# A change to a kernel

A Trainium2 kernel in raw Bass. Each change is traced through the code before it is run; then its result is given, and at the end why.

## The inputs

From the reference program:

~~~python
kernel_name = 'mk_seq_postln_d2_jaxref_r8_7576e4'
~~~

The reference program's inputs, by name, type and shape:

~~~text
L0_attn_x: float32 [2, 1024, 128]
L0_attn_W_K: float32 [16, 64, 128]
L0_attn_W_Q: float32 [16, 64, 128]
L0_attn_W_V: float32 [16, 64, 128]
L0_attn_W_O: float32 [128, 1024]
L0_ffn_W_r: float32 [128, 128]
L0_ffn_W_k: float32 [128, 128]
L0_ffn_W_v: float32 [128, 128]
L0_ffn_mu_r: float32 [128]
L0_ffn_mu_k: float32 [128]
L1_attn_bv_q: float32 [16, 8]
L1_attn_bv_k: float32 [16, 8]
L1_attn_bv_v: float32 [16, 8]
L1_ffn_Wr: float32 [128, 8]
L1_ffn_br: float32 [8]
L1_ffn_W1: float32 [8, 128, 128]
L1_ffn_b1: float32 [8, 128]
L1_ffn_W2: float32 [8, 128, 128]
L1_ffn_b2: float32 [8, 128]
~~~

## The kernel

This version passes the check below. Parts that the changes do not touch are left out, as marked.

~~~python
from contextlib import ExitStack
import concourse.bass as bass
from concourse import mybir
ALU = mybir.AluOpType
ACT = mybir.ActivationFunctionType
AX = mybir.AxisListType
F32 = mybir.dt.float32
F32R = mybir.dt.float32r
BF16 = mybir.dt.bfloat16
P = 128
B = 2
T = 1024
NB = T // P
HALF = 512
# ... lines 15 to 34 stand in the diff
        def sem(name):
# ... lines 36 to 50 stand in the diff
        e = [[sb(f"e{h}{n}", [P, T]) for n in range(RING)] for h in range(2)]
# ... lines 52 to 78 stand in the diff
        rec_ready = sem("rec_ready")
        v_scaled_ready = sem("v_scaled_ready")
# ... lines 81 to 395 stand in the diff
EPS = 1e-5
def norm_buffers(sb, sem, name):
    return {"stats": [sb(f"{name}_stats{n}", [P, GB, 6]) for n in range(2)],
            "moments": [sb(f"{name}_moments{n}", [P, GB, 2]) for n in range(2)],
            "std": [sb(f"{name}_std{n}", [P, GB]) for n in range(2)],
            "stats_ready": sem(f"{name}_stats_ready"), "variance_ready": sem(f"{name}_variance_ready"),
            "std_ready": sem(f"{name}_std_ready"), "inverse_ready": sem(f"{name}_inverse_ready")}
def norm_statistics(nc, dve, norm, g, y):
    stats, moments = norm["stats"][g % 2], norm["moments"][g % 2]
    for j in range(GB):
# ... lines 406 to 409 left out
def norm_root(nc, act, norm, g, eps):
    act.wait_ge(norm["variance_ready"], (g + 1) * GB)
    nc.scalar.activation(norm["std"][g % 2][:, :], norm["moments"][g % 2][:, :, 1], ACT.Sqrt,
                         bias=eps).then_inc(norm["std_ready"], 1)
def norm_apply(nc, dve, norm, g, y, out, ready):
# ... lines 415 to 418 left out
    for j in range(GB):
        last = nc.vector.tensor_scalar(out[:, j, :], y[:, j, :], moments[:, j, 0:1], std[:, j:j + 1],
                                       ALU.subtract, ALU.mult)
# ... lines 422 to 424 left out
QUAD = 4
QUADS = B * H1 // QUAD
PARTS = 3
STACK = 96
BLOCK_STEPS = [[0], [1], [2], [3], [4, 5], [6, 7]]
KEY_PIECES = {0: [(0, 0, 512), (512, 512, 512)], 1: [(128, 128, 384), (512, 512, 512)],
              2: [(256, 256, 256), (512, 512, 512)], 3: [(384, 384, 128), (512, 512, 512)],
              4: [(512, 512, 512)], 5: [(128, 640, 384)], 6: [(0, 768, 256)], 7: [(256, 896, 128)]}
SPAN = [(0, 1024), (128, 1024), (256, 1024), (384, 1024), (128, 1024), (0, 384)]
# ... lines 434 to 445 left out
def mix_and_sigmoid_attention(nc, psum, x_rows, wo, w_o_loaded, w_rkv, columns, sign_v, z_t, q_parts, k_parts, y3, acc_read, x3_ready, norm3, experts, last_part):
    with ExitStack() as ctx:
        def sb(name, shape, dt=F32):
            return ctx.enter_context(nc.sbuf_tensor("m_" + name, shape, dt))
        def sem(name):
            return ctx.enter_context(nc.semaphore("m_" + name))
        bank_a = [psum[:, g * HALF:(g + 1) * HALF] for g in range(GROUPS)]
        bank_b = [psum[:, (GROUPS + g) * HALF:(GROUPS + g + 1) * HALF] for g in range(GROUPS)]
        tiles = [psum[:, 2 * n * HALF:2 * (n + 1) * HALF] for n in range(SLOTS)]
# ... lines 455 to 460 left out
        def in_work(width=HALF):
# ... lines 462 to 482 left out
        k_stack = [sb(f"k{n}", [STACK, QUAD, T], BF16) for n in range(2)]
        values = [sb(f"v{n}", [P, NB, QUAD, 32]) for n in range(2)]
        x_loaded = sem("x_loaded")
# ... lines 486 to 497 left out
        v_psum = sem("v_psum")
# ... lines 499 to 503 left out
        high_ready = sem("high_ready")
# ... lines 505 to 508 left out
        parts_stored = [sem(f"parts_stored{b}") for b in range(B)]
# ... lines 510 to 518 left out
        stacked = [sem(f"stacked{n}") for n in range(2)]
        values_ready = sem("values_ready")
        scores_ready = sem("scores_ready")
# ... lines 522 to 528 left out
        ident, from_key_on = experts["consts"][:, P:2 * P], experts["consts"][:, 2 * P:3 * P]
# ... lines 530 to 533 left out
        def first(s):
            return isinstance(s, int) and s == 0
        def rows(g):
# ... lines 537 to 547 left out
        def _(sp):
            sp.dma_start(x1[:, :, :], x_rows).then_inc(x_loaded, 16)
            sp.dma_start(cols[:, 0:4], columns).then_inc(small_loaded, 16)
            sp.dma_start(sv[:, :], sign_v.partition_broadcast(P)).then_inc(small_loaded, 16)
            sp.dma_start(experts["consts"][:, :], experts["consts_dram"]).then_inc(small_loaded, 16)
# ... lines 553 to 561 left out
            def load(s, par):
                for r, q_src, k_src in stack_loads(s):
                    sp.dma_start(q_stack[par][r, :, :], q_src).then_inc(stacked[par], 16)
                    sp.dma_start(k_stack[par][r, :, :], k_src).then_inc(stacked[par], 16)
# ... lines 566 to 580 left out
            def body(s, par):
                sp.wait_ge(scores_ready, (s - 1) * NT)
                load(s, par)
# ... lines 584 to 588 left out
        def _(pool):
# ... lines 590 to 603 left out
        def _(pe):
            def project(g, half):
                for j in range(half * GB // 2, (half + 1) * GB // 2):
                    n = g * GB + j
                    for pair in range(PAIRS):
                        step = n // NB * PAIRS + pair
                        m = pe.matmul(bank_a[g][:, j * P:(j + 1) * P],
                                      z_t[:, step * T + n % NB * P:step * T + (n % NB + 1) * P], wo[:, pair, :],
                                      start=(pair == 0), stop=(pair == PAIRS - 1))
                if half == 1:
                    m.then_inc(out_ready, 1)
# ... lines 615 to 664 left out
            def scores(s, par, at):
                k, j = at // QUAD, at % QUAD
                tile = tiles[at % SLOTS]
                if not (first(s) and at < SLOTS):
                    pe.wait_ge(attn_ready, s * NT + (at - SLOTS + 1))
                for i in BLOCK_STEPS[k]:
                    keys = k_stack[par][:, j, i * P:(i + 1) * P]
                    for col, q0, width in KEY_PIECES[i]:
                        m = pe.matmul(tile[:, col:col + width], keys, q_stack[par][:, j, q0:q0 + width], start=True, stop=True)
                m.then_inc(scores_ready, 1)
            def weigh(s, par, k, piece):
                if k == 0 and piece == 0:
                    pe.wait_ge(values_ready, s + 1)
                if k == 0 and first(s):
                    pe.wait_ge(parts_ready, GROUPS)
                elif k == 0:
                    pe.wait_ge(acc_read[piece], s)
                if piece == 0:
                    pe.wait_ge(masked_ready, s * NT + (k + 1) * QUAD)
                i, (col, q0, width) = [(i, cut) for i in BLOCK_STEPS[k] for cut in KEY_PIECES[i]][piece]
                for j in range(QUAD):
                    m = pe.matmul(acc[32 * j:32 * j + 32, q0:q0 + width], values[par][:, i, j, :],
                                  a[j][k % RING1][:, col:col + width], start=(i == 0), stop=True,
                                  skip_group_check=True)
                if piece == 1:
                    m.then_inc(steps_done, 1)
            def body(s, par):
                if first(s):
                    pe.wait_ge(first_queries, LOADS // 2)
                    pe.wait_ge(first_keys, LOADS // 2)
                else:
                    pe.wait_ge(stacked[par], s * (LOADS // 2) + (LOADS // 2 if par else 0))
                for at in range(NT):
                    scores(s, par, at)
                    for back, k, piece in pieces_at(at):
                        if not (back and first(s)):
                            weigh(s - back, (par + back) % 2, k, piece)
# ... lines 702 to 713 left out
        def _(act):
            def transposed1(g):
                act.wait_ge(x1t_psum, g + 1)
                b, t0 = g // 2, g % 2 * HALF
# ... lines 718 to 721 left out
                for n, c in ((0, OMR), (1, OMK)):
                    nc.scalar.activation(mixed[n][g % 2], x1t[:, b, t0:t0 + HALF], ACT.Identity,
                                         scale=cols[:, c:c + 1]).then_inc(prev_ready, 1)
# ... lines 725 to 759 left out
            def body(s):
                for k in range(NS):
                    for j in range(QUAD):
                        at = k * QUAD + j
                        act.wait_ge(scores_ready, s * NT + (at + 1))
                        if not (first(s) and k < RING1) and j == 0:
                            act.wait_ge(steps_done, s * NS + (k - RING1 + 1))
                        c0, c1 = SPAN[k]
                        nc.scalar.activation(a[j][k % RING1][:, c0:c1], tiles[at % SLOTS][:, c0:c1], ACT.Sigmoid,
                                             scale=4.0 * DH1 ** -0.5).then_inc(attn_ready, 1)
# ... lines 770 to 949 left out
    def sb(name, shape, dt=F32):
        return ctx.enter_context(nc.sbuf_tensor("e_" + name, shape, dt))
    x = {"consts": sb("consts", [P, 3 * P + E1]), "consts_dram": consts,
         "w_router": sb("wr", [P, 32]), "b_router": sb("br", [P, E1]),
         "w1": z_t[:, 14 * T:15 * T], "w2": z_t[:, 15 * T:16 * T].rearrange("p (e d) -> p e d", e=E1), "b1": sb("b1", [P, E1]),
         "b2": sb("b2", [PAD, GB * P]),
         "w1_hi": sb("w1_hi", [P, E1 * P], F32R), "w1_lo": sb("w1_lo", [P, E1 * P], F32R)}
# ... lines 957 to 960 left out
def mixture_of_experts(nc, ctx, psum, experts, z_t, y3, acc_read, x3_ready, norm3, out):
    N = B * NB
    def sb(name, shape, dt=F32):
        return ctx.enter_context(nc.sbuf_tensor("e_" + name, shape, dt))
    def sem(name):
        return ctx.enter_context(nc.semaphore("e_" + name))
# ... lines 967 to 980 left out
    consts_f = experts["consts"]
    ident = consts_f[:, P:2 * P]
# ... lines 983 to 987 left out
    free = iter(range(0, QUAD * RING1 * T, HALF))
    def in_z_t(width=HALF):
# ... lines 990 to 1018 left out
    exp_ready = sem("exp_ready")
# ... lines 1020 to 1051 left out
    def tensor_program(pe):
# ... lines 1053 to 1070 left out
        def places(g):
# ... lines 1072 to 1074 left out
            for back in range(1, GB):
                m = pe.matmul(at[:, back:GB, :], ones[:, :], chosen[g][:, 0:GB - back, :], start=False, stop=True,
                              skip_group_check=True)
            if g >= 1:
                pe.wait_ge(earlier_ready, g)
                m = pe.matmul(at, ones[:, :], earlier[g % 2][:, :].unsqueeze(1).broadcast_to([P, GB, E1]), start=False, stop=True,
                              skip_group_check=True)
# ... lines 1082 to 1090 left out
        def bias(g):
# ... lines 1092 to 1147 left out
    def scalar_program(act):
# ... lines 1149 to 1153 left out
        def exponentials(g):
            act.wait_ge(shifted_ready, g + 1)
            nc.scalar.activation(ex[g % 2][:, :, :], ex[g % 2][:, :, :], ACT.Exp).then_inc(exp_ready, 1)
# ... lines 1157 to 1161 left out
        def turned_weight(g):
# ... lines 1163 to 1165 left out
            nc.scalar.activation(weight_t[g % 2][:, :], weight_bank[g % 2], ACT.Copy).then_inc(weight_t_ready, 1)
        def copied_logits(g):
# ... lines 1168 to 1170 left out
            nc.scalar.activation(logits_t[g % 2][:, :], small_bank[g % 2][:, 0:P], ACT.Copy).then_inc(logits_t_ready, 1)
# ... lines 1172 to 1182 left out
        for step in range(GROUPS * E1):
# ... lines 1184 to 1187 left out
            nc.scalar.activation(hid[step % 2][:, :], hidden_bank[step % 2], ACT.Relu,
                                 bias=b1s[:, x:x + 1]).then_inc(hid_ready, 1)
# ... lines 1190 to 1203 left out
    def vector_program(dve):
        def wide(x):
# ... lines 1206 to 1212 left out
        def choose(g):
            p = g % 2
            dve.wait_ge(logits_psum, g + 1)
            nc.vector.tensor_tensor(logits[p][:, :, :], logits_bank[g % 2],
                                    br[:, :].unsqueeze(1).broadcast_to([P, GB, E1]), ALU.add).then_inc(routed[g], 1)
            dve.wait_ge(routed[g], 1)
            nc.vector.tensor_reduce(top[p][:, :], logits[p][:, :, :], AX.X, ALU.max).then_inc(routed[g], 1)
            dve.wait_ge(routed[g], 2)
            nc.vector.tensor_tensor(ex[p][:, :, :], logits[p][:, :, :], wide(top[p]), ALU.subtract).then_inc(shifted_ready, 1)
            nc.vector.tensor_tensor(tied[p][:, :, :], logits[p][:, :, :], wide(top[p]), ALU.is_equal).then_inc(routed[g], 1)
            dve.wait_ge(routed[g], 3)
            nc.vector.tensor_tensor(tied[p][:, :, :], tied[p][:, :, :],
                                    consts_f[:, 3 * P:3 * P + E1].unsqueeze(1).broadcast_to([P, GB, E1]), ALU.mult).then_inc(routed[g], 1)
            dve.wait_ge(routed[g], 4)
            nc.vector.tensor_reduce(top[p][:, :], tied[p][:, :, :], AX.X, ALU.max).then_inc(routed[g], 1)
            dve.wait_ge(routed[g], 5)
            nc.vector.tensor_tensor(chosen[g][:, :, :], tied[p][:, :, :], wide(top[p]), ALU.is_equal).then_inc(chosen_ready, 1)
        def scale(g):
            p = g % 2
            dve.wait_ge(exp_ready, g + 1)
            nc.vector.tensor_reduce(gate[p][:, :], ex[p][:, :, :], AX.X, ALU.add).then_inc(routed[g], 1)
# ... lines 1234 to 1238 left out
            nc.vector.tensor_tensor(gx[p][:, :, :], x3[:, rows(g), :], gate[p][:, :].unsqueeze(2).broadcast_to([P, GB, P]),
                                    ALU.mult).then_inc(gx_ready, 1)
        def accumulate(g):
# ... lines 1242 to 1245 left out
            nc.vector.tensor_reduce(group_sum[:, :], chosen[g][:, :, :].rearrange("p j e -> p e j"), AX.X,
                                    ALU.add).then_inc(group_summed, 1)
# ... lines 1248 to 1250 left out
            else:
                nc.vector.tensor_tensor(after[:, :], earlier[g % 2][:, :], group_sum[:, :], ALU.add).then_inc(earlier_ready, 1)
        def weigh(g):
            p = g % 2
            dve.wait_ge(places_psum, g + 1)
            nc.vector.tensor_scalar(placed[p][:, :, :], places_bank[g % 2], float(CAPACITY), None,
                                    ALU.is_lt).then_inc(routed[g], 1)
            dve.wait_ge(routed[g], 8)
            nc.vector.tensor_tensor(placed[p][:, :, :], placed[p][:, :, :], chosen[g][:, :, :], ALU.mult).then_inc(routed[g], 1)
            dve.wait_ge(routed[g], 9)
            nc.vector.tensor_tensor(weight[g][:, 0:GB * E1].rearrange("p (j e) -> p j e", j=GB), placed[p][:, :, :],
                                    wide(gate[p]), ALU.mult).then_inc(weight_ready, 1)
        def low_part(g):
            dve.wait_ge(gxt_high, g + 1)
            nc.vector.tensor_tensor(gxt_lo[g % 2][:, :], turned_bank[g % 2], gxt_hi[g % 2][:, :].bitcast(F32),
                                    ALU.subtract).then_inc(gxt_ready, 1)
        def begin(g):
            dve.wait_ge(bias_psum, g + 1)
            nc.vector.tensor_tensor(y[:, rows(g), :], blocks(turned_bank[g % 2]), x3[:, rows(g), :], ALU.add).then_inc(y_ready, 1)
# ... lines 1270 to 1302 left out
        for step in range(GROUPS * E1):
# ... lines 1304 to 1309 left out
            if x == 3 and g + 1 < GROUPS:
                weigh(g + 1)
# ... lines 1312 to 1317 left out
            for n, at in ((2, 2), (3, 9)):
                if step == at + 3:
                    choose(n)
                if step == at + 4:
                    scale(n)
                    if n + 1 < GROUPS:
                        accumulate(n)
        statistics4(GROUPS - 1)
        apply4(GROUPS - 1)
    return {"sync": sync_program, "gpsimd": gpsimd_program, "tensor": tensor_program, "scalar": scalar_program,
            "vector": vector_program}
def build(nc, a, out):
    q_parts = nc.dram_tensor("q_parts", (PARTS, P, B * T), BF16, kind="Internal").ap()
    k_parts = nc.dram_tensor("k_parts", (PARTS, P, B * T), BF16, kind="Internal").ap()
# ... lines 1332 to 1341 stand in the diff
        acc_read = [ctx.enter_context(nc.semaphore(f"acc_read{n}")) for n in range(2)]
        norm3 = norm_buffers(lambda name, shape: ctx.enter_context(nc.sbuf_tensor(name, shape, F32)),
                             lambda name: ctx.enter_context(nc.semaphore(name)), "norm3")
        last_part = mixture_of_experts(nc, ctx, psum, experts, z_t, y3, acc_read, x3_ready, norm3, out)
        mix_and_sigmoid_attention(nc, psum, a["x_rows"], wo, w_o_loaded, a["w_rkv"], a["columns"], a["sign_v"], z_t,
                                  q_parts, k_parts, y3, acc_read, x3_ready, norm3, experts, last_part)
def kernel(**inputs):
    import numpy as np
    import concourse.bacc as bacc
    from concourse.bass_utils import run_bass_kernel_spmd
    x = {name: np.asarray(value) for name, value in inputs.items()}
    def rows(y):
        return y.reshape(-1, P, y.shape[-1]).transpose(1, 0, 2)
    heads = np.stack([x["L0_attn_W_K"], x["L0_attn_W_Q"], x["L0_attn_W_V"]])
    e1 = x["L1_ffn_W1"].shape[0]
    arrays = {
        "x_t": x["L0_attn_x"].transpose(0, 2, 1).reshape(B * P, T),
        "x_rows": rows(x["L0_attn_x"]),
        "w_kq": heads[0:2].reshape(2, PAIRS, P, P).transpose(1, 3, 0, 2).reshape(PAIRS * P, 2 * P),
        "w_v": heads[2].reshape(PAIRS // 2, 2 * P, P).transpose(0, 2, 1).reshape(PAIRS // 2 * P, 2 * P),
        "w_o": x["L0_attn_W_O"].reshape(P, PAIRS, P).transpose(2, 1, 0),
        "w_rkv": np.stack([x["L0_ffn_W_r"].T, x["L0_ffn_W_k"].T, x["L0_ffn_W_v"].T], axis=1),
        "columns": np.stack([x["L0_ffn_mu_r"], x["L0_ffn_mu_k"], x["L1_attn_bv_q"].reshape(-1),
# ... lines 1365 to 1369 left out
        "b1": x["L1_ffn_b1"].T,
        "w2": x["L1_ffn_W2"].transpose(1, 0, 2),
        "b2": x["L1_ffn_b2"],
        "consts": np.concatenate([np.tril(np.ones((P, P))), np.eye(P), np.triu(np.ones((P, P))),
# ... lines 1374 to 1383 left out
~~~

## The check

Each version is built for the chip and then run in the instruction-level simulator with its race detector on. The run must end, and the outputs must be finite and agree with the reference within bounds. A version can fail by a data race, a semaphore race, a deadlock, NaN or inf, wrong values, a read of memory that it has not written, or a refusal by the build. The simulator fills memory that was never written with NaN and refuses most reads of bytes that still belong to an earlier tile.

## Change 1, to the kernel above

~~~diff
--- before.py
+++ after.py
@@ -15,20 +15,38 @@
 PAIRS = 8
 DH0 = 64
 STEPS = B * PAIRS
-TILES = [[(0, 7)], [(1, 7)], [(0, 6)], "k", "q", [(1, 6)], [(0, 5)], [(1, 5)], [(1, 4)], "v", [(1, 3), (1, 2)], [(0, 4)], [(0, 3), (0, 2)], [(0, 1), (0, 0)], [(1, 1), (1, 0)]]
 SLOTS = 3
-SCALE_AT = {2: [(1, 1), (1, 0), (0, 7)], 6: [(0, 6)], 8: [(0, 5)], 12: [(0, 4)], 13: [(0, 3), (0, 2)]}
-WEIGH_AT = {1: [(1, 3)], 2: [(1, 2)], 4: [(1, 1), (1, 0)], 6: [(0, 7)], 8: [(0, 6)], 12: [(0, 5)], 13: [(0, 4)]}
-COPY_AT = 4
-def left_over(table):
-    return [i for k in sorted(table) for back, i in table[k] if back]
-UNITS = [unit for tile in TILES if tile not in ("k", "q", "v") for unit in tile]
-UNIT_AT = {unit: n for n, unit in enumerate(UNITS)}
+RING = 5
+LARGEST = 3e38
+TILES = [(7,), "k", (6,), "q", (5,), (3,), (4,), "v", (2,), (1, 0)]
+INVERT_AT = {2: [(0, 7)], 5: [(0, 6)], 6: [(0, 5)], 8: [(0, 3)], 9: [(0, 4)], 0: [(1, 2)], 1: [(1, 1), (1, 0)]}
+WEIGH_AT = {3: [(0, 7)], 5: [(0, 6)], 7: [(0, 5), (0, 3)], 9: [(0, 4)], 1: [(1, 2), (1, 1), (1, 0)]}
+COPY_AT = 2
+BLOCKS_AT = [i for what in TILES if what not in ("k", "q", "v") for i in what]
+PLACE = {i: n for n, i in enumerate(BLOCKS_AT)}
 PIECES = {7: [(0, 0, 512), (512, 512, 512)], 6: [(0, 0, 512), (512, 512, 384)],
-          5: [(128, 0, 384), (512, 384, 384)], 4: [(256, 0, 256), (512, 256, 384)],
-          3: [(0, 0, 512)], 2: [(512, 0, 384)], 1: [(0, 0, 256)], 0: [(512, 0, 256)]}
-RING = 4
-def softmax_attention(nc, psum, x_t, w_kq, w_v, consts, z_t, k_hi, w_o, w_o_loaded):
+          5: [(128, 0, 384), (512, 384, 384)], 4: [(256, 0, 256), (512, 256, 384)]}
+def has(s, what):
+    return what not in ("k", "q", "v") or s <= (STEPS - 3 if what == "v" else STEPS - 2)
+def slots_of():
+    at, users, free = {}, {}, 0
+    before = {}
+    fills = [(-1, "k"), (-1, "q"), (-2, "v"), (-1, "v")]
+    fills += [(s, what) for s in range(STEPS) for what in TILES if has(s, what)]
+    for fill in fills:
+        wide = 2 if isinstance(fill[1], tuple) and fill[1][0] >= 4 else 1
+        at[fill] = [(free + n) % SLOTS for n in range(wide)]
+        before[fill] = [(users[slot], n) for n, slot in enumerate(at[fill]) if slot in users]
+        for n, slot in enumerate(at[fill]):
+            users[slot] = (fill, n)
+        free += wide
+    return at, before
+SLOT_AT, USED_BEFORE = slots_of()
+def number(s, i, h):
+    return (s * NB + PLACE[i]) * 2 + h
+def place(s, i):
+    return s * NB + PLACE[i]
+def softmax_attention(nc, psum, x_t, w_kq, w_v, tril, z_t, wo, w_o, w_o_loaded):
     with ExitStack() as ctx:
         def sb(name, shape, dt=F32):
             return ctx.enter_context(nc.sbuf_tensor("a0_" + name, shape, dt))
@@ -36,15 +54,14 @@
             return ctx.enter_context(nc.semaphore("a0_" + name))
         tiles = [psum[:, 2 * n * HALF:2 * (n + 1) * HALF] for n in range(SLOTS)]
         z_acc = psum[:, 2 * SLOTS * HALF:]
+        x_raw = [z_t[:, (14 + b) * T:(15 + b) * T] for b in range(B)]
+        w_raw = z_t[:, 12 * T:12 * T + PAIRS * 2 * P]
+        wv_raw = z_t[:, 11 * T:12 * T]
+        tril_raw = z_t[:, 10 * T:10 * T + P]
         x_hi, x_lo = sb("x_hi", [P, B * T], F32R), sb("x_lo", [P, B * T], F32R)
-        w_raw = sb("w", [P, 2 * P])
-        w_hi, w_lo = sb("w_hi", [P, 2 * P], F32R), sb("w_lo", [P, 2 * P], F32R)
-        wv_raw = sb("wv", [P, 2 * P])
-        wv_hi, wv_lo = sb("wv_hi", [P, 2 * P], F32R), sb("wv_lo", [P, 2 * P], F32R)
-        xv_hi, xv_lo = sb("xv_hi", [P, HALF], F32R), sb("xv_lo", [P, HALF], F32R)
-        k_lo, q_hi, q_lo = (sb(n, [P, T], F32R) for n in ("k_lo", "q_hi", "q_lo"))
-        k_stack, qh_stack, ql_stack = ([[sb(f"{s}{n}{h}", [P, T], F32R) for h in range(2)] for n in range(2)]
-                                       for s in ("ks", "qh", "ql"))
+        w_hi, w_lo = sb("w_hi", [P, PAIRS * 2 * P], F32R), sb("w_lo", [P, PAIRS * 2 * P], F32R)
+        wv_hi, wv_lo = sb("wv_hi", [P, T], F32R), sb("wv_lo", [P, T], F32R)
+        k_hi, k_lo, q_hi, q_lo = ([sb(f"{name}{n}", [P, T], F32R) for n in range(2)] for name in ("kh", "kl", "qh", "ql"))
         V_SET = NB * 2 * P
         v_all = sb("v", [P, 2 * V_SET])
         v_scaled = [sb(f"vs{n}", [P, 2, DH0]) for n in range(RING)]
@@ -52,27 +69,22 @@
         row_min = sb("min", [P, 2, NB])
         row_sum = sb("sum", [P, 2, NB])
         row_rec = sb("rec", [P, NB, 2])
-        consts_f = e[0][2][:, 0:2 * P]
-        ident = sb("ident", [P, P], BF16)
-        above = sb("above", [P, P], BF16)
-        consts_loaded = sem("consts_loaded")
-        consts_ready = sem("consts_ready")
+        masks = sb("masks", [P, T], BF16)
+        x_loaded = [sem(f"x_loaded{b}") for b in range(B)]
         w_loaded = sem("w_loaded")
+        w_rest_loaded = sem("w_rest_loaded")
         wv_loaded = sem("wv_loaded")
-        xv_loaded = sem("xv_loaded")
-        x_loaded = [sem(f"x_loaded{b}") for b in range(B)]
+        tril_loaded = sem("tril_loaded")
+        masks_ready = sem("masks_ready")
         x_high_ready = sem("x_high_ready")
         x_low_ready = sem("x_low_ready")
         w_high_ready = sem("w_high_ready")
         w_low_ready = sem("w_low_ready")
-        wv_high_ready = sem("wv_high_ready")
-        wv_low_ready = sem("wv_low_ready")
         kq_psum = sem("kq_psum")
         v_psum = sem("v_psum")
         high_ready = sem("high_ready")
         low_ready = sem("low_ready")
         v_ready = sem("v_ready")
-        stacked = [sem(f"stacked{h}") for h in range(2)]
         scores_ready = sem("scores_ready")
         min_ready = sem("min_ready")
         exp_ready = sem("exp_ready")
@@ -81,315 +93,247 @@
         z_steps = sem("z_steps")
         z_copied = sem("z_copied")
         def ring_free(eng, s, i):
-            if not (isinstance(s, int) and 8 * s + 7 - i < RING):
-                eng.wait_ge(z_steps, s * 8 + (8 - i - RING))
-        def has(s, what):
-            return not isinstance(s, int) or s <= (STEPS - 3 if what == "v" else STEPS - 2)
+            if place(s, i) >= RING:
+                eng.wait_ge(z_steps, place(s, i) - RING + 1)
+        def tile_of(s, what, n=0):
+            return tiles[SLOT_AT[s, what][n]]
+        def scored(s, what, i, h):
+            w = (i + 1) * P
+            if i >= 4:
+                return tile_of(s, what, h)[:, PIECES[i][0][0]:PIECES[i][0][0] + w]
+            col = h * HALF + sum((j + 1) * P for j in what[:what.index(i)])
+            return tile_of(s, what)[:, col:col + w]
         block = ctx.enter_context(nc.Block())
         @block.sync
         def _(sp):
-            x_raw = e[0][0][:, :], e[0][1][:, :]
-            def load_w(n):
-                if not (isinstance(n, int) and n == 0):
-                    sp.wait_ge(w_low_ready, n)
-                sp.dma_start(w_raw[:, :], w_kq[bass.ds(n % PAIRS * P, P), :]).then_inc(w_loaded, 16)
-            def load_wv(n):
-                if not (isinstance(n, int) and n == 0):
-                    sp.wait_ge(wv_low_ready, n)
-                sp.dma_start(wv_raw[:, :], w_v[bass.ds(n // 2 % (PAIRS // 2) * P, P), :]).then_inc(wv_loaded, 16)
-            def load_xv(v):
-                sp.wait_ge(v_psum, v)
-                at = bass.ds(v // PAIRS * T + v % 2 * HALF, HALF)
-                sp.dma_start(xv_hi[:, :].bitcast(F32), x_hi[:, at].bitcast(F32)).then_inc(xv_loaded, 16)
-                sp.dma_start(xv_lo[:, :].bitcast(F32), x_lo[:, at].bitcast(F32)).then_inc(xv_loaded, 16)
-            def stack(n, par):
-                heads = [(h, slice(h * DH0, (h + 1) * DH0)) for h in range(2)]
-                sp.wait_ge(low_ready, n * 2 + 1)
-                for h, rows in heads:
-                    for half, part in ((slice(0, DH0), k_hi), (slice(DH0, P), k_lo)):
-                        sp.dma_start(k_stack[par][h][half, :].bitcast(F32), part[rows, :].bitcast(F32)).then_inc(stacked[h], 16)
-                sp.wait_ge(low_ready, n * 2 + 2)
-                for h, rows in heads:
-                    for half in (slice(0, DH0), slice(DH0, P)):
-                        sp.dma_start(qh_stack[par][h][half, :].bitcast(F32), q_hi[rows, :].bitcast(F32)).then_inc(stacked[h], 16)
-                        sp.dma_start(ql_stack[par][h][half, :].bitcast(F32), q_lo[rows, :].bitcast(F32)).then_inc(stacked[h], 16)
-            def body(s, par):
-                stack(s + 1, 1 - par)
-                load_w(s + 2)
-                if par == 1:
-                    load_wv(s + 3)
-                load_xv(s + 3)
-            load_w(0)
+            pairs = w_kq.rearrange("(n p) c -> p n c", p=P)
+            w_parts = w_raw.rearrange("p (n c) -> p n c", c=2 * P)
+            sp.dma_start(w_parts[:, 0:1, :], pairs[:, 0:1, :]).then_inc(w_loaded, 16)
             sp.dma_start(x_raw[0], x_t[0:P, :]).then_inc(x_loaded[0], 16)
-            load_wv(0)
-            sp.dma_start(consts_f, consts).then_inc(consts_loaded, 16)
+            sp.dma_start(wv_raw.rearrange("p (n c) -> p n c", c=2 * P), w_v.rearrange("(n p) c -> p n c", p=P)).then_inc(wv_loaded, 16)
+            sp.dma_start(tril_raw, tril).then_inc(tril_loaded, 16)
             sp.dma_start(x_raw[1], x_t[P:2 * P, :]).then_inc(x_loaded[1], 16)
-            load_w(1)
-            stack(0, 0)
-            load_wv(2)
-            load_xv(2)
-            body(0, 0)
-            with sp.Fori(0, STEPS // 2 - 2) as u:
-                body(u * 2 + 1, 1)
-                body(u * 2 + 2, 0)
-            stack(STEPS - 2, 0)
-            load_w(STEPS - 1)
-            stack(STEPS - 1, 1)
-            for h in range(2):
-                sp.wait_ge(stacked[h], STEPS * 96)
-            sp.dma_start(k_hi[:, :].bitcast(F32), w_o.rearrange("p n d -> p (n d)")).then_inc(w_o_loaded, 16)
+            sp.dma_start(w_parts[:, 1:, :], pairs[:, 1:, :]).then_inc(w_rest_loaded, 16)
+            sp.dma_start(wo[:, :, :], w_o).then_inc(w_o_loaded, 16)
         @block.tensor
         def _(pe):
             def project(n, what, tile):
-                if what == "k":
-                    pe.wait_ge(w_low_ready, n + 1)
                 c = "kq".index(what)
-                cs = slice(c * P, (c + 1) * P)
+                cs = slice((n % PAIRS * 2 + c) * P, (n % PAIRS * 2 + c + 1) * P)
                 for c0 in (0, HALF):
-                    at = bass.ds(n // PAIRS * T + c0, HALF)
+                    at = slice(n // PAIRS * T + c0, n // PAIRS * T + c0 + HALF)
                     pe.matmul(tile[:, c0:c0 + HALF], w_hi[:, cs], x_hi[:, at], start=True, stop=False)
                     pe.matmul(tile[:, c0:c0 + HALF], w_hi[:, cs], x_lo[:, at], start=False, stop=False)
                     m = pe.matmul(tile[:, c0:c0 + HALF], w_lo[:, cs], x_hi[:, at], start=False, stop=True)
                 m.then_inc(kq_psum, 1)
-            def project_values(v, half, x_parts, tile):
-                pe.wait_ge(wv_low_ready, v + (2 - half))
-                if x_parts is XV:
-                    pe.wait_ge(xv_loaded, v * 32 - 32)
+            def project_values(v, tile):
+                cs = slice(v // 2 % (PAIRS // 2) * 2 * P, (v // 2 % (PAIRS // 2) + 1) * 2 * P)
                 for i in range(NB // 2):
-                    hi, lo = (x[:, i * P:(i + 1) * P] for x in x_parts)
+                    t0 = v // PAIRS * T + (v % 2 * NB // 2 + i) * P
+                    hi, lo = (x[:, t0:t0 + P] for x in (x_hi, x_lo))
                     out = tile[:, i * 2 * P:(i + 1) * 2 * P]
-                    pe.matmul(out, hi, wv_hi[:, :], start=True, stop=False)
-                    pe.matmul(out, hi, wv_lo[:, :], start=False, stop=False)
-                    m = pe.matmul(out, lo, wv_hi[:, :], start=False, stop=True)
+                    pe.matmul(out, hi, wv_hi[:, cs], start=True, stop=False)
+                    pe.matmul(out, hi, wv_lo[:, cs], start=False, stop=False)
+                    m = pe.matmul(out, lo, wv_hi[:, cs], start=False, stop=True)
                 m.then_inc(v_psum, 1)
-            XV = (xv_hi, xv_lo)
-            def scores(par, unit, tile):
-                h, i = unit
-                keys = k_stack[par][h][:, i * P:(i + 1) * P]
-                pieces = PIECES[i]
-                for col, q0, n in pieces:
-                    out = tile[:, col:col + n]
-                    diagonal = (col, q0, n) == pieces[-1]
-                    pe.matmul(out, keys, qh_stack[par][h][:, q0:q0 + n], start=True, stop=False)
-                    if diagonal:
-                        diag = col + i * P - q0
-                        pe.matmul(tile[:, diag:diag + P], ident[:, :], above[:, :], start=False, stop=False,
-                                  skip_group_check=True)
-                    m = pe.matmul(out, keys, ql_stack[par][h][:, q0:q0 + n], start=False, stop=True)
-                m.then_inc(scores_ready, 1)
+            def scores(s, what):
+                par = s % 2
+                for i in what:
+                    keys = slice(i * P, (i + 1) * P)
+                    out = [scored(s, what, i, h) for h in range(2)]
+                    pieces = PIECES[i] if i >= 4 else [(0, 0, (i + 1) * P)]
+                    for n, (col, q0, width) in enumerate(pieces):
+                        cut = slice(col - pieces[0][0], col - pieces[0][0] + width)
+                        for k_part, q_part in ((k_hi, q_hi), (k_hi, q_lo), (k_lo, q_hi)):
+                            for h in range(2):
+                                rows = slice(h * DH0, (h + 1) * DH0)
+                                m = pe.matmul(out[h][:, cut], k_part[par][rows, keys], q_part[par][rows, q0:q0 + width],
+                                              start=(k_part is k_hi and q_part is q_hi), stop=(k_part is k_lo))
+                                if k_part is k_lo and n == len(pieces) - 1:
+                                    m.then_inc(scores_ready, 1)
             def weigh(s, i):
-                pe.wait_ge(v_scaled_ready, s * 8 + (8 - i))
-                if i == NB - 1 and not (isinstance(s, int) and s == 0):
+                pe.wait_ge(v_scaled_ready, place(s, i) + 1)
+                if PLACE[i] == 0 and s > 0:
                     pe.wait_ge(z_copied, s)
-                w = (i + 1) * P
+                w, n = (i + 1) * P, place(s, i) % RING
                 for c0, c1 in ((0, min(w, HALF)), (HALF, w)):
                     if c1 <= c0:
                         continue
                     for h in range(2):
-                        m = pe.matmul(z_acc[h * DH0:(h + 1) * DH0, c0:c1], v_scaled[i % RING][:, h, :],
-                                      e[h][i % RING][:, c0:c1], start=(i == NB - 1),
+                        m = pe.matmul(z_acc[h * DH0:(h + 1) * DH0, c0:c1], v_scaled[n][:, h, :],
+                                      e[h][n][:, c0:c1], start=(PLACE[i] == 0),
                                       stop=True, skip_group_check=True)
                 m.then_inc(z_steps, 1)
-            def tile_free(s, k):
-                k -= SLOTS
-                while True:
-                    if k < 0:
-                        s, k = s - 1, k + len(TILES)
-                    if isinstance(s, int) and s < 0:
-                        return
-                    if TILES[k] not in ("k", "q", "v") or has(s, TILES[k]):
-                        break
-                    k -= SLOTS
-                if TILES[k] == "v":
-                    pe.wait_ge(v_ready, s + 3)
-                elif TILES[k] in ("k", "q"):
-                    pe.wait_ge(low_ready, (s + 1) * 2 + 1 + "kq".index(TILES[k]))
+            def tile_free(s, what):
+                for ((t, user), n), _ in USED_BEFORE[s, what]:
+                    if user == "v":
+                        pe.wait_ge(v_ready, t + 3)
+                    elif user in ("k", "q"):
+                        pe.wait_ge(low_ready, (t + 1) * 2 + 1 + "kq".index(user))
+                    else:
+                        pe.wait_ge(exp_ready, number(t, user[-1], n if user[0] >= 4 else 1) + 1)
+            def fill(s, what):
+                tile_free(s, what)
+                if what == "v":
+                    project_values(s + 2, tile_of(s, what))
+                elif what in ("k", "q"):
+                    if s == 0:
+                        pe.wait_ge(w_low_ready, 3)
+                    if s == PAIRS - 1:
+                        pe.wait_ge(x_low_ready, 2)
+                    project(s + 1, what, tile_of(s, what))
                 else:
-                    pe.wait_ge(exp_ready, s * 16 + UNIT_AT[TILES[k][-1]] + 1)
-            def body(s, par):
+                    if what == TILES[0]:
+                        pe.wait_ge(low_ready, s * 2 + 2)
+                    scores(s, what)
+            pe.wait_ge(w_low_ready, 1)
+            pe.wait_ge(x_low_ready, 1)
+            fill(-1, "k")
+            fill(-1, "q")
+            pe.wait_ge(w_low_ready, 2)
+            fill(-2, "v")
+            fill(-1, "v")
+            for s in range(STEPS):
                 for k, what in enumerate(TILES):
-                    tile = tiles[k % SLOTS]
-                    if what not in ("k", "q", "v"):
-                        tile_free(s, k)
-                        if k < 2:
-                            pe.wait_ge(stacked[k], s * 96 + 96)
-                        for unit in what:
-                            scores(par, unit, tile)
-                    elif has(s, what):
-                        tile_free(s, k)
-                        if what == "v":
-                            project_values(s + 2, par, XV, tile)
-                        else:
-                            project(s + 1, what, tile)
+                    if has(s, what):
+                        if what == "v" and s + 2 == PAIRS:
+                            pe.wait_ge(x_low_ready, 2)
+                        fill(s, what)
                     for back, i in WEIGH_AT.get(k, []):
-                        if not (back and isinstance(s, int) and s == 0):
+                        if s - back >= 0:
                             weigh(s - back, i)
-            pe.wait_ge(x_low_ready, 1)
-            project(0, "k", tiles[0])
-            project(0, "q", tiles[1])
-            project_values(0, 0, (x_hi, x_lo), tiles[2])
-            pe.wait_ge(low_ready, 1)
-            project_values(1, 1, (x_hi[:, HALF:], x_lo[:, HALF:]), tiles[0])
-            pe.wait_ge(low_ready, 2)
-            pe.wait_ge(v_ready, 2)
-            pe.wait_ge(consts_ready, 1)
-            body(0, 0)
-            with pe.Fori(0, STEPS // 2 - 2) as u:
-                body(u * 2 + 1, 1)
-                body(u * 2 + 2, 0)
-            for s in range(STEPS - 3, STEPS):
-                body(s, s % 2)
-            for i in left_over(WEIGH_AT):
-                weigh(STEPS - 1, i)
+            for k in sorted(WEIGH_AT):
+                for back, i in WEIGH_AT[k]:
+                    if back:
+                        weigh(STEPS - 1, i)
         @block.scalar
         def _(act):
-            def high(n, what, tile):
+            def high(n, what):
                 c = "kq".index(what)
                 act.wait_ge(kq_psum, n * 2 + (1 + c))
-                if what == "k" and not (isinstance(n, int) and n == 0):
-                    act.wait_ge(stacked[0], n * 96)
-                    act.wait_ge(stacked[1], n * 96)
+                tile = tile_of(n - 1, what)
                 if what == "k":
-                    nc.scalar.activation(k_hi[:, :], tile[:, :], ACT.Copy).then_inc(high_ready, 1)
+                    nc.scalar.activation(k_hi[n % 2][:, :], tile[:, :], ACT.Copy).then_inc(high_ready, 1)
                 else:
-                    nc.scalar.activation(q_hi[:, :], tile[:, :], ACT.Copy, scale=-DH0 ** -0.5).then_inc(high_ready, 1)
-            def split_weights(n):
-                act.wait_ge(w_loaded, n * 16 + 16)
-                if not (isinstance(n, int) and n == 0):
-                    act.wait_ge(kq_psum, n * 2)
-                nc.scalar.activation(w_hi[:, :], w_raw[:, :], ACT.Copy).then_inc(w_high_ready, 1)
-            def split_value_weights(n):
-                act.wait_ge(wv_loaded, n * 8 + 16)
-                if not (isinstance(n, int) and n == 0):
-                    act.wait_ge(v_psum, n)
-                nc.scalar.activation(wv_hi[:, :], wv_raw[:, :], ACT.Copy).then_inc(wv_high_ready, 2)
-            def values(v, half, tile):
+                    nc.scalar.activation(q_hi[n % 2][:, :], tile[:, :], ACT.Copy, scale=-DH0 ** -0.5).then_inc(high_ready, 1)
+            def values(v):
                 act.wait_ge(v_psum, v + 1)
-                if not (isinstance(v, int) and v - half <= 2):
-                    act.wait_ge(v_scaled_ready, (v - half - 2) * 8)
-                at = bass.ds(v // 2 % 2 * V_SET + half * (V_SET // 2), V_SET // 2)
-                nc.scalar.activation(v_all[:, at], tile[:, :], ACT.Copy).then_inc(v_ready, 1)
-            def exponentials(s, unit, tile):
-                h, i = unit
-                n = UNIT_AT[unit]
+                first = v - v % 2
+                if first > 2:
+                    act.wait_ge(v_scaled_ready, (first - 2) * NB)
+                at = v // 2 % 2 * V_SET + v % 2 * (V_SET // 2)
+                nc.scalar.activation(v_all[:, at:at + V_SET // 2], tile_of(v - 2, "v")[:, :], ACT.Copy).then_inc(v_ready, 1)
+            def exponentials(s, what, i):
                 ring_free(act, s, i)
-                act.wait_ge(min_ready, s * 16 + (n + 1))
-                w, col = (i + 1) * P, PIECES[i][0][0]
-                nc.scalar.activation(e[h][i % RING][:, 0:w], tile[:, col:col + w], ACT.Exp, bias=row_min[:, h, i:i + 1],
-                                     scale=-1.0, accum_out=row_sum[:, h, i:i + 1]).then_inc(exp_ready, 1)
+                for h in range(2):
+                    act.wait_ge(min_ready, number(s, i, h) + 1)
+                    nc.scalar.activation(e[h][place(s, i) % RING][:, 0:(i + 1) * P], scored(s, what, i, h), ACT.Exp,
+                                         bias=row_min[:, h, i:i + 1], scale=-1.0,
+                                         accum_out=row_sum[:, h, i:i + 1]).then_inc(exp_ready, 1)
             def copy_z(s):
-                act.wait_ge(z_steps, s * 8 + 8)
-                nc.scalar.activation(z_t[:, bass.ds(s * T, T)], z_acc[:, :], ACT.Copy).then_inc(z_copied, 1)
-            def body(s, par):
-                if has(s, "k"):
-                    split_weights(s + 1)
-                if has(s, "v") and par == 0:
-                    split_value_weights(s + 2)
-                for k, what in enumerate(TILES):
-                    tile = tiles[k % SLOTS]
-                    if what not in ("k", "q", "v"):
-                        for unit in what:
-                            exponentials(s, unit, tile)
-                    elif what == "v" and has(s, what):
-                        values(s + 2, par, tile)
-                    elif what != "v" and has(s, what):
-                        high(s + 1, what, tile)
-                    if k == COPY_AT and not (isinstance(s, int) and s == 0):
-                        copy_z(s - 1)
+                act.wait_ge(z_steps, s * NB + NB)
+                nc.scalar.activation(z_t[:, s * T:(s + 1) * T], z_acc[:, :], ACT.Copy).then_inc(z_copied, 1)
             def split_x(b):
                 act.wait_ge(x_loaded[b], 16)
-                nc.scalar.activation(x_hi[:, b * T:(b + 1) * T], e[0][b][:, :], ACT.Copy).then_inc(x_high_ready, 1)
-            split_weights(0)
+                nc.scalar.activation(x_hi[:, b * T:(b + 1) * T], x_raw[b], ACT.Copy).then_inc(x_high_ready, 1)
+            act.wait_ge(w_loaded, 16)
+            nc.scalar.activation(w_hi[:, 0:2 * P], w_raw[:, 0:2 * P], ACT.Copy).then_inc(w_high_ready, 1)
             split_x(0)
-            split_value_weights(0)
-            high(0, "k", tiles[0])
-            high(0, "q", tiles[1])
-            values(0, 0, tiles[2])
-            values(1, 1, tiles[0])
-            split_x(1)
-            act.wait_ge(x_low_ready, 2)
-            act.wait_ge(consts_ready, 1)
-            body(0, 0)
-            with act.Fori(0, STEPS // 2 - 2) as u:
-                body(u * 2 + 1, 1)
-                body(u * 2 + 2, 0)
-            for s in range(STEPS - 3, STEPS):
-                body(s, s % 2)
+            act.wait_ge(wv_loaded, 16)
+            nc.scalar.activation(wv_hi[:, :], wv_raw, ACT.Copy).then_inc(w_high_ready, 1)
+            high(0, "k")
+            high(0, "q")
+            values(0)
+            values(1)
+            act.wait_ge(w_rest_loaded, 16)
+            nc.scalar.activation(w_hi[:, 2 * P:], w_raw[:, 2 * P:], ACT.Copy).then_inc(w_high_ready, 1)
+            for s in range(STEPS):
+                for k, what in enumerate(TILES):
+                    if what == "v" and has(s, what):
+                        values(s + 2)
+                    elif what in ("k", "q") and has(s, what):
+                        high(s + 1, what)
+                    elif what not in ("k", "q", "v"):
+                        for i in what:
+                            exponentials(s, what, i)
+                    if k == COPY_AT and s > 0:
+                        copy_z(s - 1)
+                    if k == 4 and s == 0:
+                        split_x(1)
             copy_z(STEPS - 1)
         @block.vector
         def _(dve):
-            def low(n, what, tile):
+            def low(n, what):
                 c = "kq".index(what)
                 dve.wait_ge(high_ready, n * 2 + (1 + c))
+                tile = tile_of(n - 1, what)
                 if what == "k":
-                    nc.vector.tensor_tensor(k_lo[:, :], tile[:, :], k_hi[:, :].bitcast(F32), ALU.subtract).then_inc(low_ready, 1)
+                    nc.vector.tensor_tensor(k_lo[n % 2][:, :], tile[:, :], k_hi[n % 2][:, :].bitcast(F32),
+                                            ALU.subtract).then_inc(low_ready, 1)
                 else:
-                    nc.vector.scalar_tensor_tensor(q_lo[:, :], tile[:, :], -DH0 ** -0.5, q_hi[:, :].bitcast(F32), ALU.mult,
-                                                   ALU.subtract).then_inc(low_ready, 1)
-            def split_weights(n):
-                dve.wait_ge(w_high_ready, n + 1)
-                nc.vector.tensor_tensor(w_lo[:, :], w_raw[:, :], w_hi[:, :].bitcast(F32), ALU.subtract).then_inc(w_low_ready, 1)
-            def split_value_weights(n):
-                dve.wait_ge(wv_high_ready, n + 2)
-                nc.vector.tensor_tensor(wv_lo[:, :], wv_raw[:, :], wv_hi[:, :].bitcast(F32),
-                                        ALU.subtract).then_inc(wv_low_ready, 2)
-            def minimum(s, unit, tile):
-                h, i = unit
-                dve.wait_ge(scores_ready, s * 16 + (UNIT_AT[unit] + 1))
-                w, col = (i + 1) * P, PIECES[i][0][0]
-                nc.vector.tensor_reduce(row_min[:, h, i:i + 1], tile[:, col:col + w], AX.X, ALU.min).then_inc(min_ready, 1)
+                    nc.vector.scalar_tensor_tensor(q_lo[n % 2][:, :], tile[:, :], -DH0 ** -0.5, q_hi[n % 2][:, :].bitcast(F32),
+                                                   ALU.mult, ALU.subtract).then_inc(low_ready, 1)
+            def minimum(s, what, i):
+                w = (i + 1) * P
+                for h in range(2):
+                    dve.wait_ge(scores_ready, number(s, i, h) + 1)
+                    here = scored(s, what, i, h)
+                    nc.vector.tensor_tensor_reduce(here, here, masks[:, T - w:T], 1.0, LARGEST, ALU.add, ALU.min,
+                                                   row_min[:, h, i:i + 1]).then_inc(min_ready, 1)
             def invert_sums(s, i):
-                dve.wait_ge(exp_ready, s * 16 + (max(UNIT_AT[(0, i)], UNIT_AT[(1, i)]) + 1))
-                if not (isinstance(s, int) and s == 0):
-                    dve.wait_ge(v_scaled_ready, s * 8 - i)
+                dve.wait_ge(exp_ready, number(s, i, 1) + 1)
+                if s > 0:
+                    dve.wait_ge(v_scaled_ready, place(s - 1, i) + 1)
                 nc.vector.reciprocal(row_rec[:, i, :], row_sum[:, :, i]).then_inc(rec_ready, 1)
-            def body(s, par):
+            def split_x(b):
+                dve.wait_ge(x_high_ready, b + 1)
+                nc.vector.tensor_tensor(x_lo[:, b * T:(b + 1) * T], x_raw[b], x_hi[:, b * T:(b + 1) * T].bitcast(F32),
+                                        ALU.subtract).then_inc(x_low_ready, 1)
+            nc.vector.memset(masks[:, 0:T - P], 0.0).then_inc(masks_ready, 1)
+            dve.wait_ge(w_high_ready, 1)
+            nc.vector.tensor_tensor(w_lo[:, 0:2 * P], w_raw[:, 0:2 * P], w_hi[:, 0:2 * P].bitcast(F32),
+                                    ALU.subtract).then_inc(w_low_ready, 1)
+            split_x(0)
+            dve.wait_ge(w_high_ready, 2)
+            nc.vector.tensor_tensor(wv_lo[:, :], wv_raw, wv_hi[:, :].bitcast(F32), ALU.subtract).then_inc(w_low_ready, 1)
+            dve.wait_ge(tril_loaded, 16)
+            nc.vector.tensor_scalar(masks[:, T - P:T], tril_raw, -1e30, 1e30, ALU.mult, ALU.add).then_inc(masks_ready, 1)
+            dve.wait_ge(masks_ready, 2)
+            low(0, "k")
+            low(0, "q")
+            dve.wait_ge(w_high_ready, 3)
+            nc.vector.tensor_tensor(w_lo[:, 2 * P:], w_raw[:, 2 * P:], w_hi[:, 2 * P:].bitcast(F32),
+                                    ALU.subtract).then_inc(w_low_ready, 1)
+            for s in range(STEPS):
                 for k, what in enumerate(TILES):
-                    tile = tiles[k % SLOTS]
                     if what in ("k", "q"):
                         if has(s, what):
-                            low(s + 1, what, tile)
+                            low(s + 1, what)
                     elif what != "v":
-                        for unit in what:
-                            minimum(s, unit, tile)
-                    if k == 0 and has(s, "k"):
-                        split_weights(s + 1)
-                    if k == 0 and has(s, "v") and par == 0:
-                        split_value_weights(s + 2)
-                    for back, i in SCALE_AT.get(k, []):
-                        if not (back and isinstance(s, int) and s == 0):
+                        for i in what:
+                            minimum(s, what, i)
+                    for back, i in INVERT_AT.get(k, []):
+                        if s - back >= 0:
                             invert_sums(s - back, i)
-            def split_x(b):
-                dve.wait_ge(x_high_ready, b + 1)
-                nc.vector.tensor_tensor(x_lo[:, b * T:(b + 1) * T], e[0][b][:, :], x_hi[:, b * T:(b + 1) * T].bitcast(F32),
-                                        ALU.subtract).then_inc(x_low_ready, 1)
-            split_weights(0)
-            split_x(0)
-            split_value_weights(0)
-            dve.wait_ge(consts_loaded, 16)
-            nc.vector.tensor_copy(ident[:, :], consts_f[:, P:2 * P])
-            nc.vector.tensor_scalar(above[:, :], consts_f[:, 0:P], -1e30, 1e30, ALU.mult, ALU.add).then_inc(consts_ready, 1)
-            low(0, "k", tiles[0])
-            low(0, "q", tiles[1])
-            split_x(1)
-            body(0, 0)
-            for s in range(1, STEPS):
-                body(s, s % 2)
-            for i in left_over(SCALE_AT):
-                invert_sums(STEPS - 1, i)
+                    if k == 5 and s == 0:
+                        split_x(1)
+            for k in sorted(INVERT_AT):
+                for back, i in INVERT_AT[k]:
+                    if back:
+                        invert_sums(STEPS - 1, i)
         @block.gpsimd
         def _(pool):
             def scale_values(s, i):
+                n = place(s, i) % RING
                 ring_free(pool, s, i)
-                pool.wait_ge(rec_ready, s * 8 + (8 - i))
-                if i == NB - 1:
-                    pool.wait_ge(v_ready, s + (2 - s % 2))
+                pool.wait_ge(rec_ready, place(s, i) + 1)
+                if PLACE[i] == 0:
+                    pool.wait_ge(v_ready, s // 2 * 2 + 2)
                 at = s // 2 % 2 * V_SET + (i * 2 + s % 2) * P
-                nc.gpsimd.tensor_tensor(v_scaled[i % RING][:, :, :],
-                                        v_all[:, at:at + P].rearrange("p (h d) -> p h d", h=2),
+                nc.gpsimd.tensor_tensor(v_scaled[n][:, :, :], v_all[:, at:at + P].rearrange("p (h d) -> p h d", h=2),
                                         row_rec[:, i, :].unsqueeze(2).broadcast_to([P, 2, DH0]), ALU.mult).then_inc(v_scaled_ready, 1)
             for s in range(STEPS):
-                for i in range(NB - 1, -1, -1):
+                for i in BLOCKS_AT:
                     scale_values(s, i)
 GB = HALF // P
 GROUPS = B * NB // GB
@@ -1332,10 +1276,9 @@
     with ExitStack() as ctx:
         psum = ctx.enter_context(nc.psum_tensor("psum", [P, 8 * HALF], F32))
         z_t = ctx.enter_context(nc.sbuf_tensor("z_t", [P, STEPS * T], F32))
-        k_hi = ctx.enter_context(nc.sbuf_tensor("k_hi", [P, T], F32R))
+        wo = ctx.enter_context(nc.sbuf_tensor("wo", [P, PAIRS, P], F32))
         w_o_loaded = ctx.enter_context(nc.semaphore("w_o_loaded"))
-        softmax_attention(nc, psum, a["x_t"], a["w_kq"], a["w_v"], a["consts"][:, 0:2 * P], z_t, k_hi, a["w_o"], w_o_loaded)
-        wo = k_hi[:, :].bitcast(F32).rearrange("p (n d) -> p n d", d=P)
+        softmax_attention(nc, psum, a["x_t"], a["w_kq"], a["w_v"], a["consts"][:, 0:P], z_t, wo, a["w_o"], w_o_loaded)
         y3 = z_t[:, QUAD * RING1 * T:QUAD * RING1 * T + B * T].rearrange("p (n d) -> p n d", d=P)
         experts = expert_buffers(nc, ctx, z_t, a["consts"], a["w_router"], a["b_router"], a["w1"], a["b1"], a["w2"], a["b2"])
         x3_ready = ctx.enter_context(nc.semaphore("x3_ready"))
~~~

### Trace

1. The diff, hunk by hunk.
   - Tables: `TILES` becomes ten entries. `INVERT_AT`, `WEIGH_AT` and `COPY_AT` are rewritten, `RING` goes 4 to 5, and `slots_of` assigns 3 PSUM slots of two banks each.
   - Buffers: raw inputs move into `z_t` columns 10T to 16T. `w_hi`/`w_lo` hold all pairs and k/q parts are double buffered. The stacks, `ident` and `above` are removed and `masks` is added.
   - Semaphores: `w_rest_loaded`, `tril_loaded` and `masks_ready` are added. `stacked`, `xv_loaded` and the `wv_*` ready semaphores are removed.
   - sync: seven loads, no loop.
   - tensor: three products per score piece with 64 contraction rows per head; new `tile_free` and `fill`.
   - scalar: per-block exponentials for both heads, and `split_x(1)` at k=4.
   - vector: `tensor_tensor_reduce` writes PSUM in place; reciprocals follow `INVERT_AT`.
   - gpsimd: `scale_values` goes through `BLOCKS_AT`.
   - build: `wo` is a 4 KiB tensor in place of `k_hi`.

2. Space. In KiB per partition: x parts 16, w parts 16, wv parts 8, k/q parts 32, v 16, `v_scaled` 2.5, e 40, masks 2, which is 132.5. With `z_t` 64 and `wo` 4 the sum is 200.5, plus under 1 for row statistics. The Trainium skill's SBUF page gives about 208 usable. The expert buffers are made after this stack closes. The space fits.

3. Raw inputs in `z_t`. Could `copy_z` overwrite unread input? `copy_z(10)` writes columns 10T to 11T, where `tril_raw` was. The vector engine reads it before `low(0, "k")`, and `copy_z(10)` waits for `z_steps` 88, which follows many vector increments. `x_raw[1]` at 15T is read at s=0. Both close through the score chain.

4. Slots at s=0. The starting fills take: k slot 0, q slot 1, v(-2) slot 2, v(-1) slot 0. Then (7) takes 1,2; k 0; (6) 1,2; q 0; (5) 1,2; (3) 0; (4) 1,2; v 0; (2) 1; (1,0) 2. At s=1, (7) takes 0,1. `tile_free` for v waits on exponential (3), h=1. For (2) it waits on (4), h=0. For k at s=1 it waits on block 0, h=1, the last user of slot 2. Slot reuse is ordered.

5. Preamble. `w_low_ready` rises to 1, 2, 3 from vector instructions after `w_high_ready` 1, 2, 3. PE waits for 1, then 2, then 3 before projecting pair 1. Scalar runs high(0) for k and q and values(0), values(1) before splitting the rest. Vector runs low(0) for k and q before waiting for `w_high_ready` 3. No cycle appears here.

6. Masks. Columns 0 to T-P are zero and the last P are `-1e30*tril+1e30`. `masks[:, T - w:T]` puts the triangle on the last block of width w. The operands are one PSUM tensor and one SBUF tensor with an fp32 PSUM output, which suits VectorE. `masks_ready` 2 precedes the first `minimum`.

7. Order of the blocks. `BLOCKS_AT` is 7,6,5,3,4,2,1,0, so `PLACE` gives 7→0, 6→1, 5→2, 3→3, 4→4, 2→5, 1→6, 0→7. Reciprocals run 7,6,5,3,4, then 2, then 1,0 in the next step. Weighings follow the same order, so counts name the right blocks. Whether each happens early enough needs a walk.

8. Walk of s=0, places 0 to 6.
   - k=3: PE `weigh(0,7)` waits for `v_scaled_ready` 1. Pool needs `rec_ready` 1, which vector gives at k=2 after `minimum` of block 6. PE filled (6) at k=2, so this is met.
   - k=5: PE fills (3), then `weigh(0,6)`. Vector runs `minimum` of 3, then inverts 6. Met.
   - `split_x(1)`: scalar runs it after exponentials of 5; vector waits at k=5. Met.
   - k=6: PE fills (4). Vector takes its minimum and inverts 5, giving `rec_ready` 3.

9. Walk at k=7. PE fills v, then `WEIGH_AT` 7 is `[(0, 5), (0, 3)]`. `weigh(0,5)` needs `v_scaled_ready` 3, available. `weigh(0,3)` executes `pe.wait_ge(v_scaled_ready, place(s, i) + 1)` with 3+1=4. Who brings it to 4? Pool's fourth `scale_values`, for block 3, executes `pool.wait_ge(rec_ready, place(s, i) + 1)`, value 4. The fourth `rec_ready` comes from `invert_sums(0, 3)`, placed by `INVERT_AT` at `8: [(0, 3)]`.

10. Vector at k=7 has `what == "v"` and no `INVERT_AT` entry, so `rec_ready` stays 3. At k=8 its body first calls `minimum(s, what, i)` for block 2, and only afterwards the loop over `INVERT_AT.get(k, [])`. That minimum executes `dve.wait_ge(scores_ready, number(s, i, h) + 1)` with number(0,2,0) = 5*2 = 10, so value 11.

11. Could `scores_ready` reach 11 otherwise? Blocks 7,6,5,3,4 give two increments each, 10 in all. The eleventh is from `scores(0, (2,))`, in `fill` at k=8 of the PE loop, after the k=7 weighings in program order. PE waits are on its own stream, so the fill cannot pass the blocked wait. The LDWEIGHTS pull-ahead the TensorE page describes does not carry MATMULs past.

12. The cycle is PE `v_scaled_ready` ≥ 4 → Pool `rec_ready` ≥ 4 → vector `scores_ready` ≥ 11 → PE fill (2), behind the first wait. No other instruction increments these three semaphores. Scalar does not help: it has finished exponentials 3 and 4 by then and waits on values(2) or the next minimum.

13. Remaining place: for (1,0), `scored` puts blocks 1 and 0 of head h in the same bank (columns h*512 and h*512+256). PE increments after block 1 and then writes block 0 while vector may access block 1. The Trainium skill's PSUM page calls this a bank collision. That tile is k=9, after the stall, so it is never reached.

14. Weighing. The bank overlap needs k=9, while the wait cycle closes at k=7 and 8 of the first step on every schedule. The forecast is a deadlock between PE, Pool and vector over block 3 at s=0.

Verdict before the run: it deadlocks (chance of passing: 3 in 100).

### Result

The version deadlocked.

~~~text
DeadlockException: Deadlock detected!
simulate(): machine quiescent with 58 timeline(s) still parked — deadlock:
  core 0 I-210: parked on SemWait { wait: SyncWait { sync_type: semaphore, id: 121, ant_name: Some("a0_v_scaled_ready"), wait_mode: sem_ge_imm, wait_value: Some(4), wait_reg: None }, receive_overhead_ns: 29 }
~~~

## Trying a fix

Steps 9 to 12 found this: `a0_v_scaled_ready`, `wait_value` 4, is the wait of `weigh(0, 3)` in `WEIGH_AT` entry 7, before the fill that entry 8 of `INVERT_AT` needs. The weighing must follow that fill; entry 8 keeps the order 7, 6, 5, 3, 4.

~~~diff
--- before.py
+++ after.py
@@ -21,5 +21,5 @@
 TILES = [(7,), "k", (6,), "q", (5,), (3,), (4,), "v", (2,), (1, 0)]
 INVERT_AT = {2: [(0, 7)], 5: [(0, 6)], 6: [(0, 5)], 8: [(0, 3)], 9: [(0, 4)], 0: [(1, 2)], 1: [(1, 1), (1, 0)]}
-WEIGH_AT = {3: [(0, 7)], 5: [(0, 6)], 7: [(0, 5), (0, 3)], 9: [(0, 4)], 1: [(1, 2), (1, 1), (1, 0)]}
+WEIGH_AT = {3: [(0, 7)], 5: [(0, 6)], 7: [(0, 5)], 8: [(0, 3)], 9: [(0, 4)], 1: [(1, 2), (1, 1), (1, 0)]}
 COPY_AT = 2
 BLOCKS_AT = [i for what in TILES if what not in ("k", "q", "v") for i in what]
~~~

TensorE now fills block 2 before waiting for count 4, so the vector engine can pass its minimum and invert block 3. That fill needs only block 4's exponential. Ring waits also close: block 0 needs `z_steps` 8s+3 and the next block 7 needs 8s+4, given at k=7 and k=8. The risk is the now reachable tile `(1, 0)`, whose two blocks share a bank per head, and any fault in left-out lines. Chance of passing: 83 in 100.

The patched version failed with a data race.

~~~text
PsumBankConflict: PSUM bank conflict (core 0): DVE READ(psum) and the earlier PE WRITE(psum) both use PSUM bank 4, partitions 0-31, and nothing orders them: the earlier instruction is PE instruction #145 and engine DVE is only synchronized with PE instructions through #139. Two engines may not access one 2048-byte PSUM bank within the same 32-partition quadrant at the same time, reads included and whether or not their bytes overlap (here partitions 0-127 on PE and 0-127 on DVE): the bank is one single-ported RAM per partition and the hardware does not arbitrate. On trn2 the NEFF runs to completion and NRT reports TRAINIUM_NC_ERROR_TYPE_PSUM_COLLISION (NRT_EXEC_COMPLETED_WITH_ERR, code 1004), a colliding read can return corrupted data and a colliding Activation or DVE write is mostly dropped; measured for every pairing of a PE write, an Activation read or write and a DVE read or write in one block, clean across quadrants and across banks. Order the two with a semaphore wait, or put them on different banks. (neuron-cc's scheduler fences such pairs, in a pass concourse does not run; Til
~~~

### A second try, on top of the first

The first deadlock is gone, and the fault named in step 13 now shows. Bank 4 is head 0's half of slot 2, where step 0 puts `(1, 0)`. Block 1 occupies columns 0 to 256 and block 0 columns 256 to 384 of that bank. `minimum` waits for block 1's last head-0 product, consistent with PE #139; block 0's last head-0 product comes six matmuls later, #145. The message is cut after these numbers. ScalarE reading block 1 beside VectorE on block 0 would be the same slip, which a later `scores_ready` wait alone leaves. Separate tiles `(1,)` and `(0,)` give both blocks their own banks against all three engines. `slots_of` then derives the reuse waits, while `PLACE` and all table keys stay valid.

~~~diff
--- before.py
+++ after.py
@@ -19,5 +19,5 @@
 RING = 5
 LARGEST = 3e38
-TILES = [(7,), "k", (6,), "q", (5,), (3,), (4,), "v", (2,), (1, 0)]
+TILES = [(7,), "k", (6,), "q", (5,), (3,), (4,), "v", (2,), (1,), (0,)]
 INVERT_AT = {2: [(0, 7)], 5: [(0, 6)], 6: [(0, 5)], 8: [(0, 3)], 9: [(0, 4)], 0: [(1, 2)], 1: [(1, 1), (1, 0)]}
 WEIGH_AT = {3: [(0, 7)], 5: [(0, 6)], 7: [(0, 5)], 8: [(0, 3)], 9: [(0, 4)], 1: [(1, 2), (1, 1), (1, 0)]}
~~~

Each step now uses 15 slots, a multiple of 3, so block 2 takes slot 1, block 1 slot 2 and block 0 slot 0. They wait for block 4's two heads and for the values copy, all issued earlier; the next block 7 waits for blocks 2 and 1, and k for block 0. No ring count changes. No space is added. What remains is a fault in later steps or the next phase that neither run reached. Chance of passing: 85 in 100.

The patched version passed the check.

The first run confirms that the deadlock is gone; the last, not made on a chip, passes. This cures both faults. It gives up the shared tile `(1, 0)`, and with it one bank pair serving both blocks. "Each step now uses 15 slots" is false for the last two: step 14 has no "v" and uses 14, step 15 uses 12. `slots_of` derives their waits too. By the code, entry 7 of `INVERT_AT` could have taken block 3 instead of the first try's move.

## Why change 1 failed

The rule that decides the deadlock comes from the code: a wait must not depend on an increment issued behind it on the same stream. Before the change each entry of `WEIGH_AT` came later than its entry in `SCALE_AT`. A chip would hang as well: the Trainium skill's page on debugging hangs lists unsatisfiable semaphore waits as a cause.

The second fault falls under the rule of the skill's PSUM page: two engines need an order per bank and quadrant, even over disjoint bytes. The old `PIECES` kept paired blocks in different banks.

The trace in hindsight. Steps 9 to 12 decided the deadlock and hold against the run. Recounted: 200.5 KiB before the row statistics, ten score increments before block 2, and wait values 4, 4 and 11.

Step 13 named the second fault. The failing run stopped before that tile, so it did not show it; the run of the first try did, between TensorE and VectorE. ScalarE's read of block 1 beside VectorE's in-place write of block 0 is a pair that the trace did not name and no message showed; it follows from the code. So does TensorE's write of block 0 beside ScalarE's read of block 1. The patched version removes all three pairs by giving the blocks separate tiles. The split of the tile without the first try's move: not run.

To carry over. When per-step tables place work on several engines, check for each consumer's slot that its producer's slot comes before any wait needing the consumer engine's next fill. For a tile holding several blocks, also check that no two engines touch the same 32-partition quadrant of a shared bank unordered, or give each block its own bank.
